# A change to a kernel

A Trainium2 kernel in raw Bass. Each change is traced through the code before it is run; then its result is given, and at the end why.

## The inputs

From the reference program:

~~~python
kernel_name = 'mk_adj_ffn_d2_adj_r2_53ece6'
~~~

The reference program's inputs, by name, type and shape:

~~~text
x: float32 [128, 64, 128]
adj: float32 [128, 64, 64]
L0_gnn_fc_w: float32 [128, 1024]
L0_gnn_fc_b: float32 [1024]
L0_gnn_q_w: float32 [128, 1]
L0_gnn_q_b: float32 [1]
L0_gnn_k_w: float32 [128, 1]
L0_gnn_k_b: float32 [1]
L0_gnn_fp_w: float32 [1024, 128]
L0_gnn_fp_b: float32 [128]
L0_ffn_route_id: int32 [64]
L0_ffn_Wi: float32 [256, 128]
L0_ffn_bi: float32 [256]
L0_ffn_Wr: float32 [2, 16, 256, 256]
L0_ffn_br: float32 [2, 16, 256]
L0_ffn_Ws: float32 [2, 1, 256, 256]
L0_ffn_bs: float32 [2, 1, 256]
L0_ffn_Wo: float32 [128, 256]
L0_ffn_bo: float32 [128]
L1_gnn_W: float32 [128, 128]
L1_gnn_b: float32 [128]
L1_ffn_W_gat: float32 [128, 16]
L1_ffn_att_src: float32 [4, 4]
L1_ffn_att_dst: float32 [4, 4]
L1_ffn_b_gat: float32 [16]
L1_ffn_ln_gamma: float32 [16]
L1_ffn_ln_beta: float32 [16]
L1_ffn_W1: float32 [4, 128, 256]
L1_ffn_b1: float32 [4, 256]
L1_ffn_W2: float32 [4, 256, 128]
L1_ffn_b2: float32 [4, 128]
L1_ffn_edge_index: int32 [2, 524288]
~~~

## The kernel

This version passes the check below. Parts that the changes do not touch are left out, as marked.

~~~python
from contextlib import ExitStack
import concourse.bass as bass
from concourse import mybir
F32 = mybir.dt.float32
BF16 = mybir.dt.bfloat16
I32 = mybir.dt.int32
U32 = mybir.dt.uint32
ALU = mybir.AluOpType
ACT = mybir.ActivationFunctionType
AX = mybir.AxisListType
P = 128
NODES = 8192
HI = NODES // P
EDGES = 524288
EPP = EDGES // P
SEGS = 4
SEG = EPP // SEGS
ROUNDS = 11
SLOTS = 8 * ROUNDS
COLS = SEGS * SLOTS
EPOCHS = -(-SEG // SLOTS)
LIST = EPOCHS * COLS
BATCH = 8
BPE = COLS // BATCH
HALF = BATCH // 2
PAIRS = BATCH // 2
QB = 4
HB = 16
TAG = 0x20000000
K = 16
SB = 13
RECORD = 3
TURN_COLS = 16
CHUNK = 6
PLACED = NODES // P * CHUNK
NOWHERE = 1 << 20
NO_RANK = float(1 << 20)
COUNTS = 3 + EPOCHS
def clear(nc, sems, pool_dma=()):
    with nc.Block() as block:
        @block.gpsimd
        def _(pool):
            for s in pool_dma:
                pool.dma_reset(range(s.num, s.num + 1))
            for s in sems:
                pool.sem_clear(s)
def fields(flat, j, dt=None):
    flat = flat if dt is None else flat.bitcast(dt)
    return flat.rearrange("p (c k) -> p c k", k=RECORD)[:, :, j]
def sort_edges(nc, edge_index, hist_keys, lists, counts_out, records, place):
    with ExitStack() as ctx:
        def sb(name, shape, dt=F32):
            return ctx.enter_context(nc.sbuf_tensor("e_" + name, shape, dt))
        def ps(name, shape, dt=F32):
            return ctx.enter_context(nc.psum_tensor("e_" + name, shape, dt))
        def sem(name):
            sems.append(ctx.enter_context(nc.semaphore("e_" + name)))
            return sems[-1]
        sems = []
        src = sb("src", [P, SEG], I32)
# ... lines 61 to 77 left out
        sums = sb("sums", [P, 2, SEGS])
# ... lines 79 to 86 left out
        ident = sb("ident", [P, P], BF16)
# ... lines 88 to 106 left out
        same = sb("same", [P, 2, BATCH, P], BF16)
# ... lines 108 to 128 left out
            def _(sp):
                for s in range(SEGS):
                    if s:
                        sp.wait_ge(decoded, s)
                    e = edge_index.rearrange("two (p e) -> two p e", p=P)
                    sp.dma_start(src[:, :], e[0, :, s * SEG:(s + 1) * SEG]).then_inc(loaded[s], 16)
                    sp.dma_start(dst[:, :], e[1, :, s * SEG:(s + 1) * SEG]).then_inc(loaded[s], 16)
                sp.wait_ge(decoded, SEGS)
                sp.dma_start(hist_keys[0], lo[:, :]).then_inc(stored, 16)
                sp.dma_start(hist_keys[1], hi[:, :]).then_inc(stored, 16)
                sp.wait_ge(stored, 32)
# ... lines 140 to 169 left out
                def link(ins):
                    steps[0] += 1
                    ins.then_inc(chain, 1)
                    dve.wait_ge(chain, steps[0])
# ... lines 174 to 200 left out
        carrier = sem("carrier")
# ... lines 202 to 231 left out
                    def link(ins):
                        nonlocal k
                        k += 1
                        ins.then_inc(chain2, 1)
                        dve.wait_ge(chain2, ep * N2 + k)
# ... lines 237 to 253 left out
        AHEAD = 2 * PAIRS
# ... lines 255 to 273 left out
        with nc.Block() as block:
            @block.sync
            def _(sp):
                ne = sp.value_load(n_epochs[0:1, 0:1], min_val=1, max_val=EPOCHS)
                with sp.Fori(0, ne) as ep:
                    sp.wait_ge(page_ready, ep + 1)
                    sp.dma_start(lists[bass.ds(ep, 1)].squeeze(0), page[:, :]).then_inc(lstored, 16)
                    sp.wait_ge(lstored, 16 * ep + 16)
                    sp.sem_inc(page_free, 1)
                sp.wait_ge(ranked, 1)
                sp.dma_start(lists[0], page[:, :]).then_inc(rstored, 16)
                sp.wait_ge(ranked, 2)
                sp.dma_start(counts_out, n_epochs[:, :]).then_inc(rstored, 16)
                sp.wait_ge(rstored, 32)
            @block.gpsimd
            def _(pool):
                pool.wait_ge(topped, 1)
                nc.gpsimd.partition_all_reduce(top_rank[:, 1:2], top_rank[:, 0:1], P,
                                               bass.bass_isa.ReduceOp.max).then_inc(topped, 1)
            @block.tensor
            def _(pe):
# ... lines 295 to 302 left out
                def transposed(b, h):
                    if h == 0:
                        for j in range(PAIRS):
                            nc.tensor.matmul(ps_first[:, j], oh_lo[:, b, :, 2 * j], oh_hi[:, b, :, 2 * j], start=True,
                                             stop=True)
                    for k in range(HALF):
                        mm = nc.tensor.transpose(ps_loT[:, k], oh_lo[:, b, :, h * HALF + k], ident[:, :])
                    mm.then_inc(loT_ps, 1)
                def row(b, q, k):
                    nc.tensor.matmul(ps_row[:, q, k], lo8[:, b, k:k + 1].to_broadcast([P, P]), ident[:, :],
                                     start=True, stop=False)
                    return nc.tensor.matmul(ps_row[:, q, k], hi8[:, b, k:k + 1].to_broadcast([P, P]), ident_hi[:, :],
                                            start=False, stop=True)
# ... lines 316 to 320 left out
                for k in range(BATCH):
                    mm = row(0, 0, k)
                mm.then_inc(rows, 1)
                with pe.Fori(0, n) as i:
                    for b in range(QB):
# ... lines 326 to 330 left out
                        for k in range(BATCH):
# ... lines 332 to 344 left out
                            if k % 2:
                                mm.then_inc(hist_up, 1)
                                nc.tensor.matmul(ps_base[:, u, k], loTb[:, u, j], first[:, u, j], start=False, stop=False,
                                                 skip_group_check=True)
                        pe.wait_ge(same_ready, g + 1)
                        for k in range(BATCH):
                            mm = nc.tensor.matmul(ps_base[:, u, k], same[:, u, k], ones[:, :], start=False, stop=True,
                                                  skip_group_check=True)
                        mm.then_inc(base_ready, 1)
            @block.scalar
            def _(act):
                n = act.value_load(n_epochs[0:1, 1:2], min_val=1, max_val=EPOCHS * BPE // QB)
                def transposed_copy(q, h):
                    half = slice(h * HALF, (h + 1) * HALF)
                    nc.scalar.copy(loT[:, q, half], ps_loT)
                def second_copy(q, h):
                    if h == 0:
                        nc.scalar.copy(first[:, q], ps_first)
                    nc.scalar.copy(loTb[:, q, h * HALF // 2:(h + 1) * HALF // 2],
                                   ps_loT.rearrange("p (j two) e -> p j two e", two=2)[:, :, 1]).then_inc(loT_sb, 1)
# ... lines 365 to 368 left out
                with act.Fori(0, n) as i:
                    for b in range(QB):
                        g = QB * i + b
                        for j in range(PAIRS):
                            act.wait_ge(hist_up, g * PAIRS + j + 1 + AHEAD)
                            nc.scalar.copy(hist[:, j % 2], ps_hist[:, 0:HI]).then_inc(hist_sb, 1)
                            h = j // 2
                            if j % 2 == 0:
# ... lines 377 to 381 left out
            def _(dve):
# ... lines 383 to 386 left out
                def link0(ins):
                    first_steps[0] += 1
                    ins.then_inc(place_chain, 1)
                    dve.wait_ge(place_chain, first_steps[0])
                valid0, pos, low, high = (slotf[:, k * COLS:(k + 1) * COLS] for k in range(4))
                tt, ts = nc.vector.tensor_tensor, nc.vector.tensor_scalar
                def segs(ap):
                    return ap.rearrange("p (s c) -> p s c", s=SEGS)
# ... lines 395 to 419 left out
                NR = 4 * QB
                def onehots(g, b):
                    c = bass.ds(g * BATCH, BATCH)
                    nc.vector.tensor_tensor(oh_lo[:, b], node_lo[:, c].unsqueeze(1).to_broadcast([P, P, BATCH]),
                                            bins[:, :, :], ALU.is_equal)
                    nc.vector.tensor_copy(lo8[:, b], node_lo[:, c])
                    nc.vector.tensor_copy(hi8[:, b], node_hi[:, c])
                    nc.vector.tensor_tensor(oh_hi[:, b], node_hi[:, c].unsqueeze(1).to_broadcast([P, HI, BATCH]),
                                            bins[:, 0:HI], ALU.is_equal).then_inc(oh_ready, 1)
# ... lines 429 to 435 left out
                        def link(ins):
                            nonlocal k
                            k += 1
                            ins.then_inc(rchain, 1)
                            dve.wait_ge(rchain, i * NR + k)
# ... lines 441 to 457 left out
                def link(ins):
                    seq[0] += 1
                    ins.then_inc(last_steps, 1)
                    dve.wait_ge(last_steps, seq[0])
# ... lines 462 to 490 left out
TILES = NODES // P
UN = 4
SHIFT = (0, 3, 6, 9)
DIM = 128
HEADS = 8
NB = 64
HID = 256
EXP0 = 16
LAYERS = 2
WROW = LAYERS * 2 * HID + LAYERS * 2
EPS = 1e-5
NEG = 1e9
SLOPE = 0.01
GH = 4
GE = 4
GAT = GH * GE
ROW = GAT + GH
COLS24 = GAT + 2 * GH
def node_layers(nc, w, x_all, hg_all, xT_dram, table, records, place, lists):
    with ExitStack() as ctx:
        def sb(name, shape, dt=F32):
            return ctx.enter_context(nc.sbuf_tensor("n_" + name, shape, dt))
        def ps(name, shape, dt=F32):
            return ctx.enter_context(nc.psum_tensor("n_" + name, shape, dt))
        def sem(name):
            sems.append(ctx.enter_context(nc.semaphore("n_" + name)))
            return sems[-1]
        sems = []
        M = sb("M", [P, HEADS, DIM])
# ... lines 520 to 530 left out
        ident = sb("ident", [P, P])
# ... lines 532 to 535 left out
        BD = sb("BD", [P, TILES, P])
        deg = sb("deg", [P, TILES])
        dinv = sb("dinv", [P, TILES])
        A = [ps(f"A{u}", [P, 512]) for u in range(UN)]
        Z = [ps(f"Z{u}", [P, 512]) for u in range(UN)]
        wdram = nc.dram_tensor("n_weff", [EXP0, P, WROW], F32).ap()
        with ExitStack() as tctx:
            def tsb(name, shape, dt=F32):
                return tctx.enter_context(nc.sbuf_tensor("s_" + name, shape, dt))
            def tsem(name):
                tsems.append(tctx.enter_context(nc.semaphore("s_" + name)))
                return tsems[-1]
# ... lines 548 to 570 left out
            NLD = 21
            with nc.Block() as block:
                @block.sync
                def _(sp):
# ... lines 575 to 593 left out
                    ):
                        sp.dma_start(dst, src).then_inc(ld, 16)
                    sp.wait_ge(consts, 8)
                    for b in (0, 1):
# ... lines 598 to 615 left out
                def _(pool):
                    nc.gpsimd.memset(ident[:, :], 0.0).then_inc(consts, 1)
                    nc.gpsimd.memset(ones[:, :], 1.0).then_inc(consts, 1)
                    nc.gpsimd.memset(half[:, :], -0.5).then_inc(consts, 1)
# ... lines 620 to 630 left out
                    def link(ins):
                        k[0] += 1
                        ins.then_inc(chain, 1)
                        dve.wait_ge(chain, k[0])
# ... lines 635 to 669 left out
                def _(pe):
                    pe.wait_ge(folded, 1)
                    for h in range(HEADS):
                        nc.tensor.matmul(A[h // 4][:, (h % 4) * DIM:(h % 4 + 1) * DIM], fcT[:, h], fp[:, h],
                                         start=True, stop=True)
                        nc.tensor.matmul(Z[0][:, 2 * h:2 * h + 2], fcT[:, h], qk[:, 0:2], start=True, stop=True)
                    for h in range(HEADS):
                        nc.tensor.matmul(Z[1][0:1, 0:DIM], fcb[:, h:h + 1], fp[:, h], start=(h == 0),
                                         stop=(h == HEADS - 1))
                    nc.tensor.matmul(Z[1][0:1, DIM:DIM + HEADS], qk[:, 2:3], fcb[:, :], start=True,
                                     stop=True).then_inc(folded, 1)
            clear(nc, tsems)
        f = sb("f", [P, UN, DIM])
        fT = sb("fT", [P, UN, P])
        stats = sb("stats", [P, UN, 6])
        mv = sb("mv", [P, UN, 2])
        ve = sb("ve", [P, UN])
        rstd = sb("rstd", [P, UN])
        delta = sb("delta", [64, HEADS])
        kd = sb("kd", [P, UN, HEADS, NB])
        sel = sb("sel", [P, UN, P])
        z = sb("z", [P, UN, HEADS, NB])
        z2 = sb("z2", [P, UN, HEADS, NB])
        zmax = sb("zmax", [P, UN, HEADS])
        zsum = sb("zsum", [P, UN, HEADS])
        atT = sb("atT", [P, UN, HEADS, NB])
        UT = sb("UT", [P, UN, HEADS, 2, NB])
        s_ = sb("s_", [P, UN, DIM])
        h1 = sb("h1", [P, UN, 2, P])
        h2 = sb("h2", [P, UN, 2, P])
        wbuf = sb("wbuf", [P, UN, WROW])
        dcol = sb("dcol", [P, UN])
        srow = sb("srow", [1, UN, P])
        prime = sb("prime", [1, UN, TILES], I32)
        prime2 = sb("prime2", [1, UN, TILES], I32)
        chunk = sb("chunk", [P, UN, CHUNK * RECORD])
        chunk_place = sb("chunk_place", [P, UN, CHUNK], I32)
        list0 = lists.rearrange("e p (c k) -> (e p c) k", k=RECORD)[0:P * COLS]
        VT = sb("VT", [P, UN, P])
        NCH = 21
        LN0, SM_A, SM_B, GATE, LN1, ADD_OUT, LN2, ADD_GNN, LN3 = 0, 2, 5, 7, 10, 12, 13, 17, 19
        TURNS = TILES // UN
        def per_tile(names):
            return {n: [sem(f"{n}{u}") for u in range(UN)] for n in names}
        S = per_tile((
            "dve", "var", "rstd", "f", "fT_ps", "fT", "xT", "kq", "q_in_sel", "kd", "scores", "shifted", "exp",
            "attn", "attn_T_ps", "attn_T", "U_ps", "UT", "y", "gate_in", "gate", "H1", "h1", "L1", "h2", "L2", "h3",
            "weights", "weights_used", "chunk", "moved", "ffn_out", "V_ps", "V", "gnn", "hg", "hg_out"))
        init = sem("init")
        consts2 = sem("consts2")
        carrier = sem("carrier")
        stored = sem("stored")
        STAGES = ("stats0", "norm0", "transpose0", "kq", "scores", "softmax", "normalise", "attn_T", "U", "y", "gate",
                  "stats1", "norm1", "transpose1", "H1", "L1", "L2", "ffn_out", "stats2", "norm2", "V", "gnn", "add_gnn",
                  "norm3", "transpose2", "hg")
        N = len(STAGES)
        def in_order(eng, stages):
            def step(k, i, u, turn_ok):
                name = STAGES[k % N]
                if name in stages and turn_ok(k // N):
                    stages[name](i + k // N, u)
            for k in range(-max(SHIFT), 0):
                for u in range(UN):
                    if k + SHIFT[u] >= 0:
                        step(k + SHIFT[u], 0, u, lambda t: True)
            with eng.Fori(0, TURNS - 1) as i:
                for k in range(N):
                    for u in range(UN):
                        step(k + SHIFT[u], i, u, lambda t: True)
            for k in range(N):
                for u in range(UN):
                    step(k + SHIFT[u], TURNS - 1, u, lambda t: t == 0)
        def tile_of(ap, i, u):
            return ap[:, bass.ds(UN * i + u, 1)]
        with nc.Block() as block:
            @block.sync
            def _(sp):
                for u in range(UN):
                    sp.dma_start(prime[:, u], w["route"].unsqueeze(0)).then_inc(S["xT"][u], 16)
                def load_weights(i, u):
                    sp.wait_ge(S["weights_used"][u], i + 1)
                    e = sp.value_load(route[0:1, bass.ds(UN * i + u, 1)], min_val=0, max_val=EXP0 - 1)
                    sp.dma_start(wbuf[:, u, :], wdram[bass.ds(e, 1)].squeeze(0)).then_inc(S["weights"][u], 16)
                def store_xT(i, u):
                    sp.wait_ge(S["fT"][u], 3 * i + 3)
                    sp.dma_start(xT_dram[:, bass.ds((UN * i + u) * P, P)], fT[:, u]).then_inc(S["xT"][u], 16)
                in_order(sp, {"scores": load_weights, "transpose2": store_xT})
                for u in range(UN):
                    sp.wait_ge(S["xT"][u], 16 * TURNS + 16)
                    sp.wait_ge(S["hg_out"][u], TURNS)
                sp.dma_start(table.rearrange("(t p) c -> p t c", p=P), hg_all[:, :, 0:ROW]).then_inc(stored, 16)
                sp.wait_ge(stored, 16)
            @block.gpsimd
            def _(pool):
                nc.gpsimd.memset(kd[:, :, :, :], 0.0).then_inc(consts2, 1)
                nc.gpsimd.memset(sel[:, :, :], 0.0).then_inc(consts2, 1)
                nc.gpsimd.memset(delta[:, :], 0.0).then_inc(consts2, 1)
                pool.wait_ge(consts2, 3)
                for b in (0, 1):
# ... lines 769 to 771 left out
                for u in range(UN):
# ... lines 773 to 775 left out
                    for b in (0, 1):
                        nc.gpsimd.memset(sel[32 * b:32 * b + 32, u, b * NB:(b + 1) * NB], 1.0).then_inc(consts2, 1)
                    nc.gpsimd.memset(sel[96:97, u, :], 1.0).then_inc(consts2, 1)
                def inv_std(ln):
                    def stage(i, u):
                        pool.wait_ge(S["var"][u], 4 * i + ln + 1)
                        nc.gpsimd.tensor_tensor(rstd[:, u:u + 1], ve[:, u:u + 1], half[:, u:u + 1],
                                                ALU.pow).then_inc(S["rstd"][u], 1)
                    return stage
                for u in range(UN):
                    pool.dma_start(prime2[:, u], w["route"].unsqueeze(0)).then_inc(S["moved"][u], 16)
                def next_chunk(i, u):
                    pool.wait_ge(S["moved"][u], 16 * CHUNK * i + 16)
                    pool.sem_inc(carrier, 1)
                    c = (UN * i + u) * CHUNK
                    nc.gpsimd.tensor_copy(chunk_place[:, u], place[:, bass.ds(c, CHUNK)]).then_inc(S["chunk"][u], 1)
                    nc.gpsimd.tensor_copy(chunk[:, u].bitcast(I32),
                                          records[:, bass.ds(c * RECORD, CHUNK * RECORD)].bitcast(I32)
                                          ).then_inc(S["chunk"][u], 1)
                def move(k):
                    def stage(i, u):
                        pool.wait_ge(S["chunk"][u], 2 * i + 2)
                        pool.sem_inc(carrier, 1)
                        nc.gpsimd.indirect_dma_start(
                            out=list0, out_offset=bass.IndirectOffsetOnAxis(ap=chunk_place[:, u, k:k + 1].bitcast(U32), axis=0),
                            in_=chunk[:, u, k * RECORD:(k + 1) * RECORD], in_offset=None, bounds_check=P * COLS - 1,
                            oob_is_err=False).then_inc(S["moved"][u], 16)
                    return stage
# ... lines 804 to 810 left out
            def _(dve):
# ... lines 812 to 816 left out
                def linker(i, u, before):
                    n = before
                    def link(ins):
                        nonlocal n
                        n += 1
                        ins.then_inc(S["dve"][u], 1)
                        dve.wait_ge(S["dve"][u], i * NCH + n)
                    return link
                def bc(ap):
                    return ap.unsqueeze(2).to_broadcast([P, HEADS, NB])
                def stats_of(i, u, before):
                    link = linker(i, u, before)
                    xt = tile_of(x_all, i, u).squeeze(1)
                    dve.sem_inc(carrier, 1)
                    link(nc.vector.bn_stats(stats[:, u], xt))
                    dve.sem_inc(carrier, 1)
                    link(nc.vector.bn_aggr(mv[:, u], stats[:, u]))
                    nc.vector.tensor_scalar(ve[:, u:u + 1], mv[:, u, 1:2], EPS, None, ALU.add).then_inc(S["var"][u], 1)
                def norm(ln):
                    def stage(i, u):
                        xt = tile_of(x_all, i, u).squeeze(1)
                        dve.wait_ge(S["rstd"][u], 4 * i + ln + 1)
                        r = rstd[:, u:u + 1]
                        if ln == 2:
                            link = linker(i, u, LN2 + 2)
                            link(nc.vector.tensor_copy(dcol[:, u:u + 1], tile_of(dinv, i, u)))
                            link(nc.vector.tensor_tensor(ve[:, u:u + 1], r, dcol[:, u:u + 1], ALU.mult))
                            r = ve[:, u:u + 1]
                        nc.vector.tensor_scalar(f[:, u], xt, mv[:, u, 0:1], r, ALU.subtract,
                                                ALU.mult).then_inc(S["f"][u], 1)
                    return stage
                def spread_keys(i, u):
                    dve.wait_ge(S["kq"][u], i + 1)
                    nc.vector.tensor_tensor(kd[0:64, u], A[u][0:64, 256:256 + NB].unsqueeze(1).to_broadcast([64, HEADS, NB]),
                                            delta[:, :].unsqueeze(2).to_broadcast([64, HEADS, NB]),
                                            ALU.mult).then_inc(S["kd"][u], 1)
                def softmax_shift(i, u):
                    link = linker(i, u, SM_A)
                    dve.wait_ge(S["scores"][u], i + 1)
                    m = tile_of(adj, i, u).to_broadcast([P, HEADS, NB])
                    link(nc.vector.tensor_tensor(z[:, u], Z[u][:, :].rearrange("p (h j) -> p h j", h=HEADS), m, ALU.add))
                    link(nc.vector.scalar_tensor_tensor(out=z2[:, u], in0=z[:, u], scalar=SLOPE, in1=z[:, u],
                                                        op0=ALU.mult, op1=ALU.max))
                    link(nc.vector.tensor_reduce(zmax[:, u], z2[:, u], AX.X, ALU.max))
                    nc.vector.tensor_tensor(z[:, u], z2[:, u], bc(zmax[:, u]), ALU.subtract).then_inc(S["shifted"][u], 1)
                def softmax_divide(i, u):
                    link = linker(i, u, SM_B)
                    dve.wait_ge(S["exp"][u], i + 1)
                    link(nc.vector.tensor_reduce(zsum[:, u], z2[:, u], AX.X, ALU.add))
                    link(nc.vector.reciprocal(zsum[:, u], zsum[:, u]))
                    nc.vector.tensor_tensor(z[:, u], z2[:, u], bc(zsum[:, u]), ALU.mult).then_inc(S["attn"][u], 1)
                def copy_U1(i, u):
                    dve.wait_ge(S["U_ps"][u], i + 1)
                    nc.vector.tensor_copy(UT[:, u, :, 1, :], A[u][:, :].rearrange("p (h j) -> p h j", h=HEADS)
                                          ).then_inc(S["UT"][u], 1)
                def gate_in(i, u):
                    dve.wait_ge(S["y"][u], i + 1)
                    nc.vector.tensor_tensor(s_[:, u], A[u][:, 0:DIM], f[:, u], ALU.add).then_inc(S["gate_in"][u], 1)
                def gate_add(i, u):
                    link = linker(i, u, GATE)
                    xt = tile_of(x_all, i, u).squeeze(1)
                    dve.wait_ge(S["gate"][u], i + 1)
                    link(nc.vector.tensor_scalar(s_[:, u], s_[:, u], 1.0, None, ALU.add))
                    link(nc.vector.reciprocal(s_[:, u], s_[:, u]))
                    link(nc.vector.tensor_tensor(xt, xt, s_[:, u], ALU.add))
                def ffn_add(i, u):
                    link = linker(i, u, ADD_OUT)
                    xt = tile_of(x_all, i, u).squeeze(1)
                    dve.wait_ge(S["ffn_out"][u], i + 1)
                    link(nc.vector.tensor_tensor(xt, xt, A[u][:, 0:DIM], ALU.add))
                def gnn_add(i, u):
                    link = linker(i, u, ADD_GNN)
                    xt = tile_of(x_all, i, u).squeeze(1)
                    dve.wait_ge(S["gnn"][u], i + 1)
                    link(nc.vector.tensor_scalar(s_[:, u], A[u][:, 384:512], dcol[:, u:u + 1], 0.0, ALU.mult, ALU.max))
                    link(nc.vector.tensor_tensor(xt, xt, s_[:, u], ALU.add))
                    stats_of(i, u, LN3)
                def keep_hg(i, u):
                    dve.wait_ge(S["hg"][u], i + 1)
                    nc.vector.tensor_copy(tile_of(hg_all, i, u).squeeze(1), A[u][:, 0:COLS24]).then_inc(S["hg_out"][u], 1)
# ... lines 897 to 903 left out
            def _(act):
                def copy_fT(k):
                    def stage(i, u):
                        act.wait_ge(S["fT_ps"][u], 3 * i + k + 1)
                        if k == 0:
                            act.wait_ge(S["xT"][u], 16 * i + 16)
                        nc.scalar.copy(fT[:, u], A[u][:, 0:P]).then_inc(S["fT"][u], 1)
                    return stage
                def copy_q(i, u):
                    act.wait_ge(S["kq"][u], i + 1)
                    nc.scalar.copy(sel[64:96, u], A[u][64:96, 256:384]).then_inc(S["q_in_sel"][u], 1)
                def exp(i, u):
                    act.wait_ge(S["shifted"][u], i + 1)
                    nc.scalar.activation(z2[:, u], z[:, u], ACT.Exp).then_inc(S["exp"][u], 1)
                def copy_attn_T(i, u):
                    act.wait_ge(S["attn_T_ps"][u], i + 1)
                    nc.scalar.copy(atT[:, u], Z[u][:, :].rearrange("p (h j) -> p h j", h=HEADS)).then_inc(S["attn_T"][u], 1)
                def copy_U0(i, u):
                    act.wait_ge(S["U_ps"][u], i + 1)
                    nc.scalar.copy(UT[:, u, :, 0, :], Z[u][:, :].rearrange("p (h j) -> p h j", h=HEADS)
                                   ).then_inc(S["UT"][u], 1)
                def gate(i, u):
                    act.wait_ge(S["gate_in"][u], i + 1)
                    nc.scalar.activation(s_[:, u], s_[:, u], ACT.Exp, scale=-1.0).then_inc(S["gate"][u], 1)
                def relu_in(i, u):
                    act.wait_ge(S["H1"][u], i + 1)
                    for c in (0, 1):
                        ins = nc.scalar.activation(h1[:, u, c], Z[u][:, c * P:(c + 1) * P], ACT.Relu, bias=bi[:, c:c + 1])
                    ins.then_inc(S["h1"][u], 1)
                def relu(l, src, dst, ready, done):
                    def stage(i, u):
                        act.wait_ge(S[ready][u], i + 1)
                        act.wait_ge(S["weights"][u], 16 * (i + 1))
                        for c in (0, 1):
                            q = LAYERS * 2 * HID + l * 2 + c
                            ins = nc.scalar.activation(dst[:, u, c], src[u][:, c * P:(c + 1) * P], ACT.Relu,
                                                       bias=wbuf[:, u, q:q + 1])
                        ins.then_inc(S[done][u], 1)
                    return stage
                def copy_V(i, u):
                    act.wait_ge(S["V_ps"][u], i + 1)
                    nc.scalar.copy(VT[:, u], A[u][:, 128:256])
                    nc.scalar.copy(srow[:, u], A[u][0:1, 256:384]).then_inc(S["V"][u], 1)
                in_order(act, {
                    "transpose0": copy_fT(0), "kq": copy_q, "softmax": exp, "attn_T": copy_attn_T, "U": copy_U0, "y": gate,
# ... lines 949 to 951 left out
            def _(pe):
# ... lines 953 to 956 left out
                def transpose(k):
                    def stage(i, u):
                        pe.wait_ge(S["f"][u], 4 * i + (1, 2, 4)[k])
                        nc.tensor.transpose(A[u][:, 0:P], f[:, u], ident[:, :]).then_inc(S["fT_ps"][u], 1)
                    return stage
                def kq(i, u):
                    pe.wait_ge(S["fT"][u], 3 * i + 1)
                    for b in (0, 1):
                        nc.tensor.matmul(A[u][32 * b:32 * b + 32, 256:256 + NB], kw[:, :],
                                         fT[:, u, b * NB:(b + 1) * NB], start=True, stop=True)
                    nc.tensor.matmul(A[u][64:96, 256:384], qw[:, :], fT[:, u], start=True, stop=True).then_inc(S["kq"][u], 1)
                def scores(i, u):
                    pe.wait_ge(S["kd"][u], i + 1)
                    pe.wait_ge(S["q_in_sel"][u], i + 1)
                    nc.tensor.matmul(Z[u][:, :], sel[:, u], kd[:, u].rearrange("p h j -> p (h j)"), start=True,
                                     stop=True).then_inc(S["scores"][u], 1)
                def attn_T(i, u):
                    pe.wait_ge(S["attn"][u], i + 1)
                    pe.sem_inc(carrier, 1)
                    for h in range(HEADS):
                        for b in (0, 1):
                            q = slice(b * NB, (b + 1) * NB)
                            mm = nc.tensor.matmul(Z[u][q, h * NB:(h + 1) * NB], z[q, u, h], ident[q, q], start=True,
                                                  stop=True)
                    mm.then_inc(S["attn_T_ps"][u], 1)
                def attend(i, u):
                    pe.wait_ge(S["attn_T"][u], i + 1)
                    for b in (0, 1):
                        q = slice(b * NB, (b + 1) * NB)
                        mm = nc.tensor.matmul((Z, A)[b][u][:, :], f[q, u], atT[q, u].rearrange("p h j -> p (h j)"),
                                              start=True, stop=True)
                    mm.then_inc(S["U_ps"][u], 1)
                def project(i, u):
                    pe.wait_ge(S["UT"][u], 2 * i + 2)
                    nc.tensor.matmul(A[u][:, 0:DIM], ones[:, :], cb[:, :], start=True, stop=False)
                    for h in range(HEADS):
                        mm = nc.tensor.matmul(A[u][:, 0:DIM], UT[:, u, h].rearrange("p b j -> p (b j)"), M[:, h],
                                              start=False, stop=(h == HEADS - 1))
                    mm.then_inc(S["y"][u], 1)
                def ffn_in(i, u):
                    pe.wait_ge(S["fT"][u], 3 * i + 2)
                    for c in (0, 1):
                        mm = nc.tensor.matmul(Z[u][:, c * P:(c + 1) * P], wiT[:, c * P:(c + 1) * P], fT[:, u],
                                              start=True, stop=True)
                    mm.then_inc(S["H1"][u], 1)
                def expert(l, dst, src, ready, done):
                    def stage(i, u):
                        pe.wait_ge(S[ready][u], i + 1)
                        pe.wait_ge(S["weights"][u], 16 * (i + 1))
                        for m in (0, 1):
                            for k in (0, 1):
                                q = (l * 2 + k) * HID + m * P
                                mm = nc.tensor.matmul(dst[u][:, m * P:(m + 1) * P], wbuf[:, u, q:q + P],
                                                      src[:, u, k], start=(k == 0), stop=(k == 1))
                        mm.then_inc(S[done][u], 1)
                    return stage
                def ffn_out(i, u):
                    pe.wait_ge(S["h3"][u], i + 1)
                    pe.sem_inc(S["weights_used"][u], 1)
                    nc.tensor.matmul(A[u][:, 0:DIM], ones[:, :], bo[:, :], start=True, stop=False)
                    for c in (0, 1):
                        mm = nc.tensor.matmul(A[u][:, 0:DIM], h1[:, u, c], woT[:, c], start=False, stop=(c == 1))
                    mm.then_inc(S["ffn_out"][u], 1)
                def neighbours(i, u):
                    pe.wait_ge(S["f"][u], 4 * i + 3)
                    bd = tile_of(BD, i, u).squeeze(1)
                    nc.tensor.matmul(A[u][:, 128:256], f[:, u], bd, start=True, stop=True)
                    nc.tensor.matmul(A[u][0:1, 256:384], dcol[:, u:u + 1], bd, start=True, stop=True).then_inc(S["V_ps"][u], 1)
                def gnn(i, u):
                    pe.wait_ge(S["V"][u], i + 1)
                    nc.tensor.matmul(A[u][:, 384:512], VT[:, u], gW[:, :], start=True, stop=False)
                    nc.tensor.matmul(A[u][:, 384:512], srow[:, u], gb[:, :], start=False, stop=True).then_inc(S["gnn"][u], 1)
                def gat_features(i, u):
                    pe.wait_ge(S["fT"][u], 3 * i + 3)
                    nc.tensor.matmul(A[u][:, 0:COLS24], fT[:, u], w24[:, :], start=True, stop=True).then_inc(S["hg"][u], 1)
                in_order(pe, {
                    "transpose0": transpose(0), "kq": kq, "scores": scores, "attn_T": attn_T, "U": attend, "y": project,
# ... lines 1034 to 1037 left out
CAP = NODES * K
OUTSIDE = float(4 * CAP)
EMPTY = -1e30
GT = 8
GROUPS = TILES // GT
NBUF = 4
GB = TURN_COLS // NBUF
MG = 512
GAT_SLOPE = 0.2
def edge_and_expert_layers(nc, w, x_all, hg_all, xT_dram, table, hist_keys, lists, counts_dram, out):
    with ExitStack() as ctx:
        def sb(name, shape, dt=F32):
            return ctx.enter_context(nc.sbuf_tensor("m_" + name, shape, dt))
        def sem(name):
            return ctx.enter_context(nc.semaphore("m_" + name))
        slots = nc.dram_tensor("m_slots", [CAP, ROW], F32).ap()
        Y = nc.dram_tensor("m_Y", [TILES, P, GE * DIM], F32).ap()
# ... lines 1055 to 1065 left out
            def _(sp):
                sp.dma_start(counts[:, :], counts_dram).then_inc(cload, 16)
                sp.wait_ge(cload, 16)
        with ExitStack() as c1:
            def sb1(name, shape, dt=F32):
                return c1.enter_context(nc.sbuf_tensor("m1_" + name, shape, dt))
            ps1 = [c1.enter_context(nc.psum_tensor(f"m1_p{k}", [P, 512], F32)) for k in range(4)]
            ps2 = [c1.enter_context(nc.psum_tensor(f"m1_q{k}", [P, 512], F32)) for k in range(2)]
            ps_hist = c1.enter_context(nc.psum_tensor("m1_hist", [P, 512], F32))
# ... lines 1075 to 1114 left out
            S = {n: c1.enter_context(nc.semaphore("m1_" + n)) for n in (
# ... lines 1116 to 1123 left out
            HALF = "(t p k) c -> p t (k c)"
            with nc.Block() as block:
                @block.sync
                def _(sp):
                    for dst, src in ((lo[:, :], hist_keys[0]), (hi[:, :], hist_keys[1])):
                        sp.dma_start(dst, src).then_inc(S["keys"], 16)
                    sp.dma_start(last[:, :], table[NODES - 1].partition_broadcast(P)).then_inc(S["small"], 16)
                    nr = sp.value_load(counts[0:1, 2:3], min_val=1, max_val=EDGES // K)
# ... lines 1132 to 1141 left out
                            sp.sem_inc(S["carrier"], 1)
# ... lines 1143 to 1150 left out
                        sp.sem_inc(S["carrier"], 1)
                @block.gpsimd
                def _(pool):
# ... lines 1154 to 1163 left out
                    NPE = 9
                    NPR = 1
                    first = sca[0].num
                    def gathers(u):
                        for k in range(GB):
                            nc.gpsimd.indirect_dma_start(
                                out=rows[:, u, k], out_offset=None, in_=table,
                                in_offset=bass.IndirectOffsetOnAxis(ap=src8[:, u, k:k + 1].bitcast(U32), axis=0)
                            ).then_inc(gat[u], 16)
                    def scatters(u):
                        for k in range(GB):
                            nc.gpsimd.indirect_dma_start(
                                out=slots, out_offset=bass.IndirectOffsetOnAxis(ap=slot8[:, u, k:k + 1].bitcast(U32), axis=0),
                                in_=rows[:, u, k], in_offset=None, bounds_check=CAP - 1, oob_is_err=False
                            ).then_inc(sca[u], 16)
# ... lines 1179 to 1183 left out
                            def link(ins):
                                nonlocal k
                                k += 1
                                ins.then_inc(S["pool"], 1)
                                pool.wait_ge(S["pool"], q * NPE + ro + k)
                                pool.sem_inc(S["carrier"], 1)
# ... lines 1190 to 1192 left out
                            pool.sem_inc(S["carrier"], 1)
# ... lines 1194 to 1205 left out
                            pool.sem_inc(S["carrier"], 1)
# ... lines 1207 to 1210 left out
                                    pool.sem_inc(S["carrier"], 1)
# ... lines 1212 to 1215 left out
                                    pool.sem_inc(S["carrier"], 1)
# ... lines 1217 to 1219 left out
                                        pool.sem_inc(S["carrier"], 1)
                                        scatters(u - 1)
                                pool.wait_ge(gat[NBUF - 1], 16 * GB * (it + 1))
                                pool.sem_inc(S["carrier"], 1)
# ... lines 1224 to 1226 left out
                            pool.sem_inc(S["carrier"], 1)
# ... lines 1228 to 1235 left out
                def _(dve):
                    cnt = [0]
                    def link(ins):
                        cnt[0] += 1
                        ins.then_inc(S["dve"], 1)
                        dve.wait_ge(S["dve"], cnt[0])
                    def bt(ap):
                        return ap.unsqueeze(2).to_broadcast([P, TILES, GH])
                    def lrelu(dst, src):
                        return nc.vector.scalar_tensor_tensor(out=dst, in0=src, scalar=GAT_SLOPE, in1=src,
                                                              op0=ALU.mult, op1=ALU.max)
# ... lines 1247 to 1288 left out
                    NG = 14 * GROUPS
                    with dve.Fori(0, nr) as ro:
                        gk = 0
                        def link(ins):
                            nonlocal gk
                            gk += 1
                            ins.then_inc(S["dvg"], 1)
                            dve.wait_ge(S["dvg"], ro * NG + gk)
# ... lines 1297 to 1303 left out
                            def over_k(ap):
                                return ap.unsqueeze(2).to_broadcast([P, GT, K, GH])
# ... lines 1306 to 1330 left out
                def _(pe):
# ... lines 1332 to 1336 left out
                    HPG = EPP // HB // (NODES // MG)
                    def hist_batch(g, n):
                        u = n % 2
                        pe.wait_ge(S["made"], 2 * (g * HPG + n + 1))
                        for c in range(HB):
                            mm = nc.tensor.matmul(ps_hist[:, 0:HI], oh_lo[:, u, :, c], oh_hi[:, u, :, c], start=False,
                                                  stop=False, skip_group_check=True)
                        mm.then_inc(S["free"], 1)
                    with pe.Fori(0, NODES // MG // 2) as i:
                        for u in (0, 1):
                            g = 2 * i + u
                            pe.wait_ge(xls[u], 16 * (i + 1))
                            for c in range(GE * 2):
                                pe.wait_ge(S["gelu"], g * 8 + c + 1)
                                mm = nc.tensor.matmul(ps1[c % 4][:, :], w1[:, c // 2, (c % 2) * P:(c % 2 + 1) * P], xg[:, u],
                                                      start=True, stop=True)
                                mm.then_inc(S["l1"], 1)
                                hist_batch(g, c)
                            pe.wait_ge(S["gelu"], g * 8 + 8 + 4)
                            for t in range(4):
                                pe.wait_ge(S["ysb"], g * 4 + t + 1)
                                for e in range(GE):
                                    nc.tensor.matmul(ps2[t % 2][:, e * DIM:(e + 1) * DIM], ones[:, :],
                                                     b2[:, e * DIM:(e + 1) * DIM], start=True, stop=False)
                                    for c in (0, 1):
                                        mm = nc.tensor.matmul(ps2[t % 2][:, e * DIM:(e + 1) * DIM], hh[:, 2 * e + c, t * P:(t + 1) * P],
                                                              w2[:, e, c], start=False, stop=(c == 1))
                                mm.then_inc(S["l2"], 1)
                                hist_batch(g, 8 + 2 * t)
                                hist_batch(g, 9 + 2 * t)
# ... lines 1367 to 1369 left out
                def _(act):
                    for dst, src in ((w1[:, :, :], w["W1"].rearrange("e d h -> d e h")), (b1[:, :], w["b1T"]),
                                     (w2[:, :, :, :].rearrange("p e c o -> p (e c) o"),
                                      w["W2"].rearrange("e (c p) o -> p (e c) o", p=P)),
                                     (b2[:, :], w["b2"].rearrange("e o -> (e o)").unsqueeze(0))):
                        act.dma_start(dst, src).then_inc(S["wl"], 16)
                    for t in range(4):
                        act.dma_start(prime[:, NBUF + t], counts_dram[0:1, :]).then_inc(yst[t], 16)
# ... lines 1378 to 1383 left out
                    def groups(i, more):
                        for u in (0, 1):
# ... lines 1386 to 1393 left out
                            for t in range(4):
                                act.wait_ge(S["l2"], g * 4 + t + 5)
                                act.wait_ge(yst[t], 16 * g + 16)
                                nc.scalar.copy(yb[:, t], ps2[t % 2][:, :]).then_inc(S["ysb"], 1)
                                act.wait_ge(S["ysb"], g * 4 + t + 3)
                                act.dma_start(Y[bass.ds(g * 4 + t, 1)].squeeze(0) if more else Y[g * 4 + t],
# ... lines 1400 to 1415 left out
        with ExitStack() as c2:
            def sb2(name, shape, dt=F32):
                return c2.enter_context(nc.sbuf_tensor("m2_" + name, shape, dt))
# ... lines 1419 to 1430 left out
            NY = 8
            NG = 4
            yl = sb2("yl", [P, NY, GE * DIM])
            S2 = {n: c2.enter_context(nc.semaphore("m2_" + n)) for n in
# ... lines 1435 to 1437 left out
            OG = 8
            with nc.Block() as block:
                @block.sync
                def _(sp):
                    for dst, src in ((bg, w["b_gat"]), (gam, w["gamma"]), (bet, w["beta"])):
                        sp.dma_start(dst[:, :], src.partition_broadcast(P)).then_inc(S2["ld"], 16)
                    with sp.Fori(0, TILES // NY) as i:
                        for t in range(NY):
                            sp.wait_ge(S2["yfree"], i * NY + t + 1)
                            sp.sem_inc(S2["carrier"], 1)
                            sp.dma_start(yl[:, t], Y[bass.ds(i * NY + t, 1)].squeeze(0)).then_inc(ys[t], 16)
                    for t in range(NY):
                        sp.wait_ge(ys[t], 16 * (TILES // NY))
                @block.gpsimd
                def _(pool):
                    nc.gpsimd.memset(hf[:, :], -0.5).then_inc(S2["pw"], 1)
                    pool.wait_ge(S2["pw"], 2)
                    nc.gpsimd.tensor_tensor(r2[:, :], r1[:, :], hf[:, :], ALU.pow).then_inc(S2["pwd"], 1)
                @block.scalar
                def _(act):
                    act.wait_ge(S2["ex"], 1)
                    nc.scalar.activation(g4[:, :, :], g4[:, :, :], ACT.Exp).then_inc(S2["exd"], 1)
                    with act.Fori(0, TILES // OG) as i:
                        act.wait_ge(S2["comb"], OG * i + OG)
                        act.dma_start(xo[:, bass.ds(i * OG, OG)], x_all[:, bass.ds(i * OG, OG)]).then_inc(S2["stored"], 16)
                    act.wait_ge(S2["stored"], 16 * (TILES // OG))
                @block.vector
                def _(dve):
                    cnt = [0]
                    def link(ins):
                        cnt[0] += 1
                        ins.then_inc(S2["dve"], 1)
                        dve.wait_ge(S2["dve"], cnt[0])
                    tt, ts, red = nc.vector.tensor_tensor, nc.vector.tensor_scalar, nc.vector.tensor_reduce
                    def f16(ap):
                        return ap.unsqueeze(2).to_broadcast([P, TILES, GAT])
                    def row(ap):
                        return ap[:, :].unsqueeze(1).to_broadcast([P, TILES, GAT])
# ... lines 1476 to 1511 left out
                    with dve.Fori(0, TILES // NY) as i:
                        for half in range(NY // NG):
                            tiles = range(half * NG, (half + 1) * NG)
                            for e in range(GE):
                                for t in tiles:
# ... lines 1517 to 1522 left out
                                    nc.vector.scalar_tensor_tensor(
                                        out=xt, in0=yl[:, t, e * DIM:(e + 1) * DIM], scalar=gs, in1=xt, op0=ALU.mult,
                                        op1=ALU.add).then_inc(S2["od"] if e < GE - 1 else S2["comb"], 1)
                            dve.wait_ge(S2["comb"], i * NY + (half + 1) * NG)
                            dve.sem_inc(S2["yfree"], NG)
_ARGS = ("x", "adj", "adjT", "fcT", "fp", "fcbT", "q_w", "k_w", "q_b", "k_b", "fp_b", "WiT", "biT", "WoT", "bo", "gWT",
         "gb", "Wgat", "att_src", "att_dst", "route", "WsT", "bsT", "WrT", "brT", "b_gat", "gamma", "beta", "W1", "b1T",
         "W2", "b2", "edges")
def program(nc, w, out):
    lists = nc.dram_tensor("edge_lists", [EPOCHS, P, COLS * RECORD], F32).ap()
    hist_keys = nc.dram_tensor("hist_keys", [2, P, EPP], BF16).ap()
    counts = nc.dram_tensor("loop_counts", [P, COUNTS], I32).ap()
    xT = nc.dram_tensor("features_T", [P, NODES], F32).ap()
    table = nc.dram_tensor("gat_table", [NODES, ROW], F32).ap()
    with ExitStack() as ctx:
        records = ctx.enter_context(nc.sbuf_tensor("first_records", [P, PLACED * RECORD], F32))
        place = ctx.enter_context(nc.sbuf_tensor("first_places", [P, PLACED], I32))
        sort_edges(nc, w["edges"], hist_keys, lists, counts, records, place)
        x_all = ctx.enter_context(nc.sbuf_tensor("x_all", [P, TILES, DIM], F32))
        hg_all = ctx.enter_context(nc.sbuf_tensor("hg_all", [P, TILES, COLS24], F32))
        node_layers(nc, w, x_all, hg_all, xT, table, records, place, lists)
        edge_and_expert_layers(nc, w, x_all, hg_all, xT, table, hist_keys, lists, counts, out)
def kernel(**inputs):
# ... lines 1546 to 1549 left out
    def lay(a):
        return np.ascontiguousarray(a)
    C = HID // P
# ... lines 1553 to 1575 left out
    for name in _ARGS:
        arrays["in_" + name] = host[name]
        w[name] = nc.dram_tensor("in_" + name, host[name].shape, mybir.dt.from_np(host[name].dtype),
                                 kind="ExternalInput").ap()
    out = nc.dram_tensor("out_x", (TILES * 2, NB, DIM), F32, kind="ExternalOutput").ap()
# ... lines 1581 to 1584 left out
~~~

## The check

Each version is built for the chip and then run in the instruction-level simulator with its race detector on. The run must end, and the outputs must be finite and agree with the reference within bounds. A version can fail by a data race, a semaphore race, a deadlock, NaN or inf, wrong values, a read of memory that it has not written, or a refusal by the build. The simulator fills memory that was never written with NaN and refuses most reads of bytes that still belong to an earlier tile.

## Change 1, to the kernel above

~~~diff
--- before.py
+++ after.py
@@ -692,7 +692,8 @@
         z2 = sb("z2", [P, UN, HEADS, NB])
         zmax = sb("zmax", [P, UN, HEADS])
         zsum = sb("zsum", [P, UN, HEADS])
-        atT = sb("atT", [P, UN, HEADS, NB])
+        atT = sb("atT", [P, UN, HEADS // 2, P])
+        f_swapped = sb("f_swapped", [P, UN, DIM])
         UT = sb("UT", [P, UN, HEADS, 2, NB])
         s_ = sb("s_", [P, UN, DIM])
         h1 = sb("h1", [P, UN, 2, P])
@@ -712,7 +713,7 @@
         def per_tile(names):
             return {n: [sem(f"{n}{u}") for u in range(UN)] for n in names}
         S = per_tile((
-            "dve", "var", "rstd", "f", "fT_ps", "fT", "xT", "kq", "q_in_sel", "kd", "scores", "shifted", "exp",
+            "dve", "var", "rstd", "f", "swapped", "fT_ps", "fT", "xT", "kq", "q_in_sel", "kd", "scores", "shifted", "exp",
             "attn", "attn_T_ps", "attn_T", "U_ps", "UT", "y", "gate_in", "gate", "H1", "h1", "L1", "h2", "L2", "h3",
             "weights", "weights_used", "chunk", "moved", "ffn_out", "V_ps", "V", "gnn", "hg", "hg_out"))
         init = sem("init")
@@ -739,6 +740,8 @@
             for k in range(N):
                 for u in range(UN):
                     step(k + SHIFT[u], TURNS - 1, u, lambda t: t == 0)
+        def heads_of(u, parity):
+            return UT[:, u].rearrange("p (m t) b j -> p t b m j", t=2)[:, parity]
         def tile_of(ap, i, u):
             return ap[:, bass.ds(UN * i + u, 1)]
         with nc.Block() as block:
@@ -753,7 +756,12 @@
                 def store_xT(i, u):
                     sp.wait_ge(S["fT"][u], 3 * i + 3)
                     sp.dma_start(xT_dram[:, bass.ds((UN * i + u) * P, P)], fT[:, u]).then_inc(S["xT"][u], 16)
-                in_order(sp, {"scores": load_weights, "transpose2": store_xT})
+                def swap_graphs(i, u):
+                    sp.wait_ge(S["f"][u], 4 * i + 1)
+                    for b in (0, 1):
+                        sp.dma_start(f_swapped[(1 - b) * NB:(2 - b) * NB, u], f[b * NB:(b + 1) * NB, u]
+                                     ).then_inc(S["swapped"][u], 16)
+                in_order(sp, {"norm0": swap_graphs, "scores": load_weights, "transpose2": store_xT})
                 for u in range(UN):
                     sp.wait_ge(S["xT"][u], 16 * TURNS + 16)
                     sp.wait_ge(S["hg_out"][u], TURNS)
@@ -867,7 +875,7 @@
                     nc.vector.tensor_tensor(z[:, u], z2[:, u], bc(zsum[:, u]), ALU.mult).then_inc(S["attn"][u], 1)
                 def copy_U1(i, u):
                     dve.wait_ge(S["U_ps"][u], i + 1)
-                    nc.vector.tensor_copy(UT[:, u, :, 1, :], A[u][:, :].rearrange("p (h j) -> p h j", h=HEADS)
+                    nc.vector.tensor_copy(heads_of(u, 1), A[u][:, :].rearrange("p (b m j) -> p b m j", b=2, j=NB)
                                           ).then_inc(S["UT"][u], 1)
                 def gate_in(i, u):
                     dve.wait_ge(S["y"][u], i + 1)
@@ -917,10 +925,10 @@
                     nc.scalar.activation(z2[:, u], z[:, u], ACT.Exp).then_inc(S["exp"][u], 1)
                 def copy_attn_T(i, u):
                     act.wait_ge(S["attn_T_ps"][u], i + 1)
-                    nc.scalar.copy(atT[:, u], Z[u][:, :].rearrange("p (h j) -> p h j", h=HEADS)).then_inc(S["attn_T"][u], 1)
+                    nc.scalar.copy(atT[:, u], Z[u][:, :].rearrange("p (m e) -> p m e", e=P)).then_inc(S["attn_T"][u], 1)
                 def copy_U0(i, u):
                     act.wait_ge(S["U_ps"][u], i + 1)
-                    nc.scalar.copy(UT[:, u, :, 0, :], Z[u][:, :].rearrange("p (h j) -> p h j", h=HEADS)
+                    nc.scalar.copy(heads_of(u, 0), Z[u][:, :].rearrange("p (b m j) -> p b m j", b=2, j=NB)
                                    ).then_inc(S["UT"][u], 1)
                 def gate(i, u):
                     act.wait_ge(S["gate_in"][u], i + 1)
@@ -972,19 +980,19 @@
                                      stop=True).then_inc(S["scores"][u], 1)
                 def attn_T(i, u):
                     pe.wait_ge(S["attn"][u], i + 1)
-                    pe.sem_inc(carrier, 1)
-                    for h in range(HEADS):
-                        for b in (0, 1):
-                            q = slice(b * NB, (b + 1) * NB)
-                            mm = nc.tensor.matmul(Z[u][q, h * NB:(h + 1) * NB], z[q, u, h], ident[q, q], start=True,
-                                                  stop=True)
+                    for m in range(HEADS // 2):
+                        mm = nc.tensor.transpose(Z[u][:, m * P:(m + 1) * P],
+                                                 z[:, u, 2 * m:2 * m + 2].rearrange("p h j -> p (h j)"), ident[:, :])
                     mm.then_inc(S["attn_T_ps"][u], 1)
                 def attend(i, u):
                     pe.wait_ge(S["attn_T"][u], i + 1)
-                    for b in (0, 1):
-                        q = slice(b * NB, (b + 1) * NB)
-                        mm = nc.tensor.matmul((Z, A)[b][u][:, :], f[q, u], atT[q, u].rearrange("p h j -> p (h j)"),
-                                              start=True, stop=True)
+                    pe.wait_ge(S["swapped"][u], 32 * i + 32)
+                    for par in (0, 1):
+                        q = slice(par * NB, (par + 1) * NB)
+                        for b in (0, 1):
+                            src = f if par == b else f_swapped
+                            mm = nc.tensor.matmul((Z, A)[par][u][:, b * 256:(b + 1) * 256], src[q, u],
+                                                  atT[q, u, :, b * NB:(b + 1) * NB], start=True, stop=True)
                     mm.then_inc(S["U_ps"][u], 1)
                 def project(i, u):
                     pe.wait_ge(S["UT"][u], 2 * i + 2)
~~~

### Trace

1. Hunks in order.
- `atT` becomes `[P, UN, HEADS // 2, P]`, and `f_swapped` `[P, UN, DIM]` is new.
- `"swapped"` gives four more semaphores.
- `heads_of(u, parity)` is a view of `UT`.
- SP gains the stage `swap_graphs` at "norm0": two DMAs from `f` to `f_swapped`.
- `copy_U1` (DVE, from A) and `copy_U0` (ACT, from Z) write `heads_of` views.
- `copy_attn_T` copies Z as `(m e)`.
- `attn_T` becomes four 128x128 transposes into Z[u]; a `sem_inc(carrier, 1)` goes.
- `attend` waits on `swapped` and runs four matmuls of 256 columns into Z[u] and A[u].

2. Space and semaphores. `atT` had 4·8·64 = 2048 fp32 per partition and now has 4·4·128 = 2048. `f_swapped` adds 4·128·4 = 2048 bytes, a small growth. `per_tile` rises from 37·4 = 148 to 152 semaphores, plus the four named ones: 156, against the 256 on the core, of which some are reserved. The semaphores of the earlier phases belong to contexts already closed.

3. Does the transpose put the right element in the right place? `z[:, u, 2 * m:2 * m + 2]` flattens to [128, 128] with column t·64 + j, where t is head parity and j the key. The row is the query, e = b·64 + i. After the transpose, Z[t·64 + j, m·128 + e] is the weight for head 2m+t. For m = 0, columns 0-127 hold heads 0 and 1; for m = 2, columns 256-383 hold heads 4 and 5; for m = 3, columns 384-511 hold heads 6 and 7. The bank has exactly 512 fp32 columns. Input, identity and output are fp32, as in `transpose(k)`.

4. Do four writes with start flags in one bank damage each other? A `first_mm` clears bits and not data, and nothing accumulates here. All four use the whole array, so no two row tiles meet in the bank. Z still held scores; those were read by `softmax_shift` before `attn`, on which PE waits. That closes it.

5. The removed `pe.sem_inc(carrier, 1)`. No printed line waits on `carrier`. What remains is a wait followed by a transpose, with the wait value a loop expression, which is exactly the form of `pe.wait_ge(S["f"][u], ...)` and then `nc.tensor.transpose` in `transpose(k)`. The protection of `z` rests on `S["attn"][u], i + 1`, which stays. No data ordering is lost.

6. `copy_attn_T`. Z as `p (m e)` with e=128 is [128, 4, 128], and the destination `atT[:, u]` is [128, 4, 128]. All bytes of `atT` for u are written before `attn_T` is incremented. `attend` waits for it.

7. Does `f_swapped` hold the graph that `attend` needs? With b=0 the DMA writes partitions 64-127 from 0-63; with b=1 it writes 0-63 from 64-127. So partitions of half `par` hold graph 1-par. In `attend`:
- par=0, b=0 uses f[0:64], graph 0.
- par=0, b=1 uses f_swapped[0:64], graph 1.
- par=1, b=0 uses f_swapped[64:128], graph 0.
- par=1, b=1 uses f[64:128], graph 1.
The moving operand `atT[q, u, :, b*NB:(b+1)*NB]` holds keys j on the same partitions and columns (m, i) for graph b. The contraction is correct in all four, and both halves of `f_swapped` are written before the first read.

8. Shapes of these matmuls. The output is [128, 256] and the moving operand [64, 4, 64], 256 elements with a step of 128 between runs. A compute operand carries several element steps after dim 0, by the Trainium skill's SBUF page. Could the builder ask for equal ranks? The earlier code flattened its contiguous operand; no printed line decides it. Element counts agree, so no hardware fault is visible.

9. PSUM banks in `attend`. The risk is two row tiles writing one bank at once. Row half par=0 writes only Z[u], at columns 0-255 and 256-511. Row half par=1 writes only A[u]. Each bank therefore sees a single row tile. The second start flag in a bank leaves the first half's data. The last matmul carries `U_ps`, and matmuls complete in program order by the skill's TensorE page.

10. `copy_U0` and `copy_U1`. `UT[:, u]` is [128, 8, 2, 64]; splitting heads as (m t) and taking t=parity gives [128, 2, 4, 64], element step b=64, m=256, j=1. The PSUM side is `p (b m j)` with m=4, the order `attend` wrote. Three free dims fit a 4-D layout. ACT writes even heads from Z and DVE odd heads from A: disjoint bytes, different banks. `project` waits for 2i+2 and reads each `UT[:, u, h]` as (b j), the earlier layout.

11. The counting on `swapped`. Each turn adds 2·16 = 32. Turn 0 waits 32, turn 7 waits 256, turn 15 waits 512; each is the full count of both DMAs. Could the next turn's DMA fill it early? SP issues turn i+1 only after `f` reaches 4(i+1)+1. `f` rises four per turn (norm0 to norm3), so that is norm0 of turn i+1, on DVE after its `copy_U1` wait on U_ps i+1, which follows PE's wait at 32i+32. Increments and wait are ordered.

12. Write after read on `f` and `f_swapped`. `norm1` overwrites `f[:, u]` in the same turn. It follows `U_ps` on DVE, hence PE's wait for both swaps, hence their reads. The `f_swapped` rewrite at turn i+1 follows `attend` i by the chain in step 11. Both are closed.

13. Can SP's new blocking wait make a cycle? SP's order is norm0, scores, transpose2 within the same shifted schedule as every engine. The norm0 wait needs DVE's norm0 at the same place in that schedule. `load_weights` needs `weights_used` i+1, raised at ffn_out of the previous turn, with the initial priming in left-out lines. `store_xT` needs fT 3i+3, from transpose2. ACT's `xT` wait needs the previous turn's store, earlier in SP's order. PE's `swapped` wait is at "U", after norm0. In the prologue u=3 (shift 9) reaches norm0 to U before the loop, with i=0 on all engines; the epilogue filter applies equally. No cycle forms.

14. Weighing. No certain fault was found. The riskiest new access is `f_swapped` read in `attend`, closed by `pe.wait_ge(S["swapped"][u], 32 * i + 32)`; that wait also protects `f` from `norm1`. A small doubt stays over the builder's view of the 3-D moving operand against a 2-D output. The forecast is that the version passes.

Verdict before the run: it passes the check (chance of passing: 84 in 100).

### Result

The version passed the check.

## Why change 1 passed

A near version failed with a data race:

~~~text
PsumBankConflict: PSUM bank conflict (core 0): PE WRITE(n_Z3) and the earlier PE WRITE(n_Z3) both use PSUM bank 7, partitions 0-31, and nothing orders them: the earlier instruction is PE instruction #2536 and engine PE is only synchronized with PE instructions through #2534. PSUM collision: two Tensor Engine matmuls from different row tiles (stationary operands at SBUF partitions 0 and 64, tiling mode 64x128) write the same PSUM bank quadrant (partitions 0-127 and 0-127) without ordering. The PE array runs different row tiles of one tiling mode concurrently; on trn2 this is NRT error 1004 (PSUM_COLLISION) at 4 or more fp32 columns per matmul and silently wrong sums at 1-2 columns.
[cut]
~~~

From that version to this one (the hunks that bear on the fault; 3 others are left out):

~~~diff
--- before.py
+++ after.py
@@ -988,9 +988,9 @@
                     pe.wait_ge(S["attn_T"][u], i + 1)
                     pe.wait_ge(S["swapped"][u], 32 * i + 32)
-                    for b in (0, 1):
-                        for par in (0, 1):
-                            q = slice(par * NB, (par + 1) * NB)
+                    for par in (0, 1):
+                        q = slice(par * NB, (par + 1) * NB)
+                        for b in (0, 1):
                             src = f if par == b else f_swapped
-                            mm = nc.tensor.matmul((Z, A)[b][u][:, par * 256:(par + 1) * 256], src[q, u],
+                            mm = nc.tensor.matmul((Z, A)[par][u][:, b * 256:(b + 1) * 256], src[q, u],
                                                   atT[q, u, :, b * NB:(b + 1) * NB], start=True, stop=True)
                     mm.then_inc(S["U_ps"][u], 1)
~~~

The change transposes `z` two heads at a time over all 128 partitions, which leaves even heads on partitions 0–63 and odd heads on 64–127; `f_swapped` supplies the other graph's rows of `f` on each half. `attend` must therefore contract 64 rows at a time, from stationary operands that start at partition 0 or 64: two row tiles. The easiest place to break was which bank each tile writes.

The passing line is `(Z, A)[par][u][:, b * 256:(b + 1) * 256]`. Both `par = 0` matmuls write Z[u], both `par = 1` matmuls write A[u], so each bank sees one row tile.

The near version wrote `(Z, A)[b][u][:, par * 256:(par + 1) * 256]` with `par` in the inner loop. For b = 0 the back-to-back matmuls came from partitions 0 and 64 and both wrote Z[u], in columns 0–255 and 256–511. Disjoint columns do not help. The message reports this on `n_Z3` and names partitions 0 and 64 in tiling mode 64x128. u = 3 fits, since only SHIFT 9 reaches stage "U" (index 8) before the loop.

The deciding rule is in the Trainium skill (PSUM and TensorE row tiling) and in the message: different row tiles may not write one bank quadrant concurrently. Program order on PE does not order them.

The trace in hindsight. Step 9 decided it: Z[u] takes only row half 0 and A[u] only row half 1, which is the exact difference from the near version. The counts hold when redone: 37·4 = 148, 152 and 156 semaphores; 32, 256 and 512 on `swapped` for turns 0, 7 and 15. Step 8's doubt about a [64, 4, 64] moving operand against a 256-column output is settled for the builder and simulator by the pass. Step 13 rested on the left-out priming of `weights_used`; the run ended, so no deadlock arose there. Chip behaviour of this version: not run.

To carry over. When a change splits a contraction into row tiles at different start partitions, list for each PSUM bank quadrant which tiles write it without a wait between; disjoint columns and PE issue order are not enough.
